# A change to a kernel

A Trainium2 kernel in Tile. Each change is traced through the code before it is run; then its result is given, and at the end why.

## The inputs

The reference program's inputs, by name, type and shape:

~~~text
x: float32 [1, 2048, 256]
ctx_1024: float32 [1, 1601, 256]
mask_Bx1xSxS2_bf0: bool [1, 1, 2048, 1601]
g_xattn: float32 [2]
g_ffn: float32 [2]
L0_xattn_wq_w: float32 [256, 256]
L0_xattn_wq_b: float32 [256]
L0_xattn_wk_w: float32 [256, 256]
L0_xattn_wk_b: float32 [256]
L0_xattn_wv_w: float32 [256, 256]
L0_xattn_wv_b: float32 [256]
L0_xattn_wo_w: float32 [256, 256]
L0_xattn_wo_b: float32 [256]
L0_xattn_ln_g: float32 [256]
L0_xattn_ln_b: float32 [256]
L0_ffn_w_gate: int32 [768, 256]
L0_ffn_w_up: int32 [768, 256]
L0_ffn_w_down: int32 [256, 768]
L1_xattn_Wq: float32 [256, 256]
L1_xattn_bq: float32 [256]
L1_xattn_Wk: float32 [256, 256]
L1_xattn_bk: float32 [256]
L1_xattn_Wv: float32 [256, 256]
L1_xattn_bv: float32 [256]
L1_xattn_Wo: float32 [256, 256]
L1_xattn_bo: float32 [256]
L1_ffn_gate_w: float32 [64, 256]
L1_ffn_gate_bias: float32 [64]
L1_ffn_Wg: float32 [64, 176, 256]
L1_ffn_Wu: float32 [64, 176, 256]
L1_ffn_Wd: float32 [64, 256, 176]
L1_ffn_Sg: float32 [352, 256]
L1_ffn_Su: float32 [352, 256]
L1_ffn_Sd: float32 [256, 352]
~~~

## The kernel

This version passes the check below. Parts that the changes do not touch are left out, as marked.

~~~python
from contextlib import ExitStack
import concourse.bass as bass
import concourse.tile as tile
from concourse import mybir
from concourse._compat import with_exitstack
F32 = mybir.dt.float32
I32 = mybir.dt.int32
U32 = mybir.dt.uint32
U8 = mybir.dt.uint8
AF = mybir.ActivationFunctionType
ALU = mybir.AluOpType
AX = mybir.AxisListType
PSUM = bass.MemoryType.PSUM
DRAM = bass.MemoryType.DRAM
P = 128
T = 2048
NK = 1601
D = 256
H = 16
HD = 16
TB = 512
NTB = T // TB
NQ = 4
KT = [(i * P, min(P, NK - i * P)) for i in range((NK + P - 1) // P)]
# ... lines 25 to 28 left out
E = 64
NG = 8
TOPG = 4
I = 176
SI = 2 * I
# ... lines 34 to 45 left out
def bc(ap, axis, n):
    x = ap.unsqueeze(axis)
    shape = list(x.shape)
    shape[axis] = n
    return x.to_broadcast(shape)
@with_exitstack
def flamingo_kernel(ctx: ExitStack, tc: tile.TileContext, a: dict, out: bass.AP):
    nc = tc.nc
    cp = ctx.enter_context(tc.tile_pool(name="cp", bufs=1, side="left"))
    small = ctx.enter_context(tc.tile_pool(name="small", bufs=4, side="left"))
    dram = ctx.enter_context(tc.tile_pool(name="dram", bufs=1, space=DRAM))
# ... lines 57 to 59 left out
    xres = cp.tile([P, T // P, D], F32, name="xres")
# ... lines 61 to 63 left out
    swg = cp.tile([P, 2, SI], F32, name="swg")
    swu = cp.tile([P, 2, SI], F32, name="swu")
# ... lines 66 to 78 left out
    nc.scalar.activation(th, rows[:, R_G : R_G + 4], AF.Tanh)
    def row(start, n=D):
        return rows[:, start : start + n]
    def blk(tb):
        return slice(4 * tb, 4 * tb + 4)
    def toks(tb):
        return slice(tb * TB, (tb + 1) * TB)
    def layernorm_pieces(src, dst, table=False):
        st = small.tile([P, 4, 6], F32, tag="st", name="st")
        mv = small.tile([P, 4, 2], F32, tag="mv", name="mv")
        rstd = small.tile([P, 4], F32, tag="rstd", name="rstd")
        shift = None if table else small.tile([P, 4], F32, tag="shift", name="shift")
        def spread(i0):
            for i in range(i0, i0 + 2):
                nc.vector.bn_stats(st[:, i, :], src[:, i, :])
                nc.vector.bn_aggr(mv[:, i, :], st[:, i, :])
        def apply():
            v = small.tile([P, 4], F32, tag="v", name="v")
            y = small.tile([P, 4], F32, tag="y", name="y")
            t = small.tile([P, 4], F32, tag="t", name="t")
            nc.vector.tensor_scalar(v, mv[:, :, 1], EPS, EPS, ALU.add, ALU.max)
            if table:
                nc.scalar.activation(t, v, AF.Sqrt)
                nc.vector.reciprocal(y, t)
                steps = 1
            else:
                nc.vector.tensor_scalar(t.bitcast(I32), v.bitcast(I32), 1, None, ALU.logical_shift_right)
                nc.vector.tensor_scalar(y.bitcast(I32), t.bitcast(I32), -1.0, float(0x5F3759DF), ALU.mult, ALU.add)
                steps = 3
            nc.vector.tensor_scalar(v, v, -0.5, None, ALU.mult)
            for i in range(steps):
                nc.vector.tensor_mul(t, y, y)
                nc.vector.tensor_mul(t, t, v)
                nc.vector.scalar_tensor_tensor(rstd if i == steps - 1 else y, t, 1.5, y, ALU.add, ALU.mult)
            if table:
                for i in range(4):
                    nc.vector.tensor_scalar(
                        dst[:, i, :], src[:, i, :], mv[:, i, 0:1], rstd[:, i : i + 1], ALU.subtract, ALU.mult
                    )
            else:
                nc.vector.scalar_tensor_tensor(shift, mv[:, :, 0], -1.0, rstd, ALU.mult, ALU.mult)
        def write(i0):
            for i in range(i0, i0 + 2):
# ... lines 122 to 131 stand in the diff
        for i in range(4):
            nc.tensor.transpose(ps[:, i * P : (i + 1) * P], src[:, i, k * P : (k + 1) * P], ident)
        if k == 0 and not both:
            nc.vector.tensor_copy(dst[:, k, :], ps)
        else:
            nc.scalar.copy(dst[:, k, :], ps)
    def transpose_block(src, dst, psum):
        for k in range(2):
            transpose_half(src, dst, psum, k)
    xtab = dram.tile([T + P, D], F32, name="xtab")
    lists = dram.tile([(E + 1) * T, 2], F32, name="lists")
    sums = [dram.tile([T + P, D], F32, name=f"sums{j}") for j in range(2)]
# ... lines 144 to 155 left out
    def init_lists(init):
# ... lines 157 to 162 left out
        nc.gpsimd.memset(nothing, 0.0)
        nc.scalar.dma_start(
            lists.rearrange("(e n s) c -> e n (s c)", n=T // P, s=P),
            bc(empty.rearrange("e p c -> e (p c)"), 1, T // P),
        )
# ... lines 168 to 174 stand in the diff
            )
        st = {}
        def choose():
            sc = st["sc"] = tile_([E], "sc")
            nc.vector.tensor_scalar_add(sc, away, 1.0)
            nc.vector.reciprocal(sc, sc)
            choice = st["choice"] = tile_([E], "choice")
            nc.vector.scalar_tensor_tensor(choice, sc, -1e30, bc(row(R_GB, E), 1, g), ALU.max, ALU.add)
            st["top"] = tile_([NG, 8], "top")
            st["masked"] = tile_([E], "masked")
            nc.vector.memset(st["masked"], 0.0)
        def best(i):
            for f in range(NG):
                nc.vector.max(st["top"][:, i, f, :], st["choice"][:, i, f * 8 : (f + 1) * 8])
        def groups():
            top = st["top"]
            gs = tile_([NG], "gs")
            nc.vector.tensor_add(gs, top[:, :, :, 0], top[:, :, :, 1])
            ahead = st["ahead"] = tile_([NG, NG], "ahead")
            tie = tile_([NG, NG], "tie")
            other, own = bc(gs, 2, NG), bc(gs, 3, NG)
            nc.vector.tensor_tensor(ahead, other, own, ALU.is_gt)
            nc.vector.tensor_tensor(tie, other, own, ALU.is_equal)
            nc.vector.tensor_mul(tie, tie, bc(tri, 1, g))
            nc.vector.tensor_add(ahead, ahead, tie)
        def mask():
            rank = tile_([NG], "rank")
            nc.vector.reduce_sum(rank, st["ahead"], axis=AX.X)
            nc.vector.tensor_scalar(rank, rank, float(TOPG), None, ALU.is_lt)
            emask = tile_([E], "emask")
            nc.vector.tensor_copy(emask.rearrange("p i (g e) -> p i g e", e=8), bc(rank, 3, 8))
            nc.vector.copy_predicated(st["masked"], emask.bitcast(U32), st["choice"])
        def eight():
            masked = st["masked"]
            rest = tile_([E], "rest")
            top8 = tile_([8], "top8")
            for i in range(g):
                nc.vector.max(top8[:, i, :], masked[:, i, :])
                nc.vector.match_replace(rest[:, i, :], top8[:, i, :], masked[:, i, :], SENTINEL)
            sel = taken[:, slice(n0, n0 + g), :]
            nc.vector.tensor_tensor(sel, rest, masked, ALU.not_equal)
            w = st["w"] = tile_([E], "w")
            nc.vector.tensor_mul(w, sel, st["sc"])
        def before():
            flat = taken[:, slice(n0, n0 + g), :].rearrange("p i e -> p (i e)")
            ps = psum()
            nc.tensor.matmul(ps[:, : g * E], earlier, flat, start=True, stop=True)
            nc.tensor.matmul(ps[:, g * E : 2 * g * E], ones, flat, start=True, stop=True)
            place = st["place"] = tile_([E], "place")
# ... lines 224 to 226 left out
        def places():
            place = st["place"]
            nc.vector.tensor_mul(place, place, taken[:, slice(n0, n0 + g), :])
            at = st["at"] = tile_([8], "at")
            for i in range(g):
                nc.vector.max(at[:, i, :], place[:, i, :])
            slot = st["slot"] = tile_([8], "slot", I32)
            nc.vector.tensor_scalar(slot, at, -1.0, None, ALU.add)
            pair = st["pair"] = tile_([8, 2], "pair")
            nc.gpsimd.iota(
                pair[:, :, :, 0],
                [[P, g], [0, 8]],
                base=n0 * P,
# ... lines 240 to 242 left out
        def same():
            eq = st["same"] = tile_([8, E], "same")
            nc.vector.tensor_tensor(eq, bc(st["place"], 2, 8), bc(st["at"], 3, E), ALU.is_equal)
        def own():
            nc.vector.tensor_mul(st["same"], st["same"], bc(st["w"], 2, 8))
        def sort():
            w8 = st["w8"] = tile_([8], "w8")
            nc.vector.reduce_sum(w8, st["same"], axis=AX.X)
        def weights():
            tot = tile_([], "tot")
            nc.vector.reduce_sum(tot, st["w8"], axis=AX.X)
            nc.vector.tensor_scalar_add(tot, tot, 1e-20)
# ... lines 255 to 263 stand in the diff
                    in_=st["pair"][:, i, k, :],
                    in_offset=None,
# ... lines 266 to 285 stand in the diff
        wq1 = att.tile([P, 2, NQ * P], F32, name="wq1")
        wo1 = att.tile([P, NQ, D], F32, name="wo1")
        maxpad = [att.tile([P, 4, P], F32, name=f"maxpad{i}") for i in range(2)]
        nc.gpsimd.memset(Va, 1.0)
        for m in maxpad:
            nc.gpsimd.memset(m, 0.0)
        with tc.tile_pool(name="wA", bufs=1, side="left") as wA, tc.tile_pool(
            name="psA", bufs=6, space=PSUM
        ) as psA:
# ... lines 295 to 300 left out
            def psum():
                return psA.tile([P, TB], F32, tag="ps", name="ps")
            with tc.tile_pool(name="kv", bufs=1, side="left") as kv, tc.tile_pool(
                name="psKV", bufs=1, space=PSUM
            ) as psKV:
                cT = kv.tile([P, 2, NK], F32, name="cT")
                wkv0 = kv.tile([P, 2, 2 * D], F32, name="wkv0")
                wk1 = kv.tile([P, 2, NQ * P], F32, name="wk1")
# ... lines 309 to 315 left out
                for tb in range(NTB):
                    nc.sync.dma_start(
                        xres[:, blk(tb), :], a["x"][toks(tb), :].rearrange("(n p) d -> p n d", p=P)
# ... lines 319 to 324 left out
                nc.sync.dma_start(swg, a["Sg"].rearrange("(k p) i -> p k i", p=P))
                nc.sync.dma_start(swu, a["Su"].rearrange("(k p) i -> p k i", p=P))
                for c, (i0, n) in enumerate(SCH):
                    nc.sync.dma_start(swd[:n, c, :], a["Sd"][i0 : i0 + n, :])
                for tb in range(NTB):
                    mk = kv.tile([P, 4, 1604], U8, tag="mk", name="mk", bufs=1)
                    nc.gpsimd.memset(mk[:, :, NK:1604], 0)
                    nc.gpsimd.dma_start(
                        mk[:, :, :NK], a["mask"][toks(tb), :].rearrange("(n p) s -> p n s", p=P)
# ... lines 334 to 336 left out
                    nc.vector.tensor_scalar(anym, anym, 0.0, SENTINEL, ALU.not_equal, ALU.mult)
                    nc.vector.tensor_scalar(pen[:, blk(tb)], anym, 1e10, None, ALU.mult)
                ktv = [psKV.tile([P, P], F32, name=f"ktv{h}") for h in range(2)]
                def ktv_step(t):
                    ks = KT[t][1]
                    for h in range(2):
                        nc.tensor.matmul(
                            ktv[h],
                            kv0[:ks, t, h * P : (h + 1) * P],
                            kv0[:ks, t, D + h * P : D + (h + 1) * P],
# ... lines 347 to 349 left out
                for t, (k0, ks) in enumerate(KT):
                    ps = psum()
                    for k in range(2):
                        nc.tensor.matmul(
                            ps[:ks, :], cT[:, k, k0 : k0 + ks], wkv0[:, k, :], start=(k == 0), stop=(k == 1)
                        )
                    nc.vector.tensor_add(kv0[:ks, t, :], ps[:ks, :], rows[:ks, R_BKV : R_BKV + 2 * D])
                    ps = psum()
                    for k in range(2):
                        nc.tensor.matmul(
                            ps[:ks, :D], cT[:, k, k0 : k0 + ks], wv1[:, k, :], start=(k == 0), stop=(k == 1)
                        )
                    nc.vector.tensor_add(
                        Va[:ks, t, :, :HD],
# ... lines 364 to 389 left out
            with tc.tile_pool(name="bA", bufs=2, side="left") as bA:
# ... lines 391 to 393 left out
                def project(tb):
                    qT = bA.tile([P, 2, TB], F32, tag="qT", name="qT")
                    cxT = bA.tile([P, 2, TB], F32, tag="cxT", name="cxT")
                    for h in range(2):
                        ps = psum()
                        for k in range(2):
                            nc.tensor.matmul(
                                ps,
                                wq0[:, k, h * P : (h + 1) * P],
                                xnT0[tb][:, k, :],
                                start=(k == 0),
                                stop=(k == 1),
                            )
                        nc.scalar.activation(qT[:, h, :], ps, AF.Identity, bias=bq0[:, h : h + 1])
                    for h in range(2):
                        ps = psum()
                        nc.tensor.matmul(ps, kvm[:, h, :], qT[:, h, :], start=True, stop=True)
                        nc.scalar.copy(cxT[:, h, :], ps)
                    return cxT
                def attend(tb, cxT):
                    y = bA.tile([P, 4, D], F32, tag="yA", name="yA")
                    z = bA.tile([P, 4, D], F32, tag="zA", name="zA", bufs=1)
                    for i in range(4):
# ... lines 417 to 426 left out
                        nc.vector.scalar_tensor_tensor(
                            y[:, i, :], ps[:, :D], pen[:, n : n + 1], row(R_BO0), ALU.add, ALU.add
# ... lines 429 to 431 left out
                    nc.vector.tensor_mul(z, z, bc(row(R_LNG), 1, 4))
                    nc.vector.tensor_add(z, z, bc(row(R_LNB), 1, 4))
                    nc.vector.scalar_tensor_tensor(
                        xres[:, blk(tb), :], z, th[:, 0:1], xres[:, blk(tb), :], ALU.mult, ALU.add
                    )
                def norm2(tb):
                    xn = bA.tile([P, 4, D], F32, tag="yA", name="xn2")
                    layernorm(xres[:, blk(tb), :], xn)
                    xnT = bA.tile([P, 2, TB], F32, tag="xnT", name="xnT2", bufs=3)
                    transpose_block(xn, xnT, psum)
                    return xnT
                def gate_up(xnT):
                    hT = []
                    for c in range(NHC):
                        pg, pu = psum(), psum()
                        for w, ps in ((wg, pg), (wu, pu)):
                            for k in range(2):
                                nc.tensor.matmul(
                                    ps, w[:, k, c * P : (c + 1) * P], xnT[:, k, :], start=(k == 0), stop=(k == 1)
                                )
                        s = bA.tile([P, TB], F32, tag="sA", name="sA")
                        nc.scalar.activation(s, pg, AF.Silu)
                        h = bA.tile([P, TB], F32, tag="hA", name="hA", bufs=NHC + 2)
                        nc.vector.tensor_mul(h, s, pu)
                        hT.append(h)
                    return hT
                def down(tb, hT):
                    for i in range(4):
                        ps = psum()
# ... lines 461 to 469 left out
                        nc.vector.scalar_tensor_tensor(
                            xres[:, n, :], ps[:, :D], th[:, 1:2], xres[:, n, :], ALU.mult, ALU.add
                        )
                for tb in range(NTB):
                    xn0[tb] = bA.tile([P, 4, D], F32, tag="xn0", name="xn0", bufs=3)
                    layernorm(xres[:, blk(tb), :], xn0[tb])
                    xnT0[tb] = bA.tile([P, 2, TB], F32, tag="xnT", name="xnT0", bufs=3)
                    transpose_block(xn0[tb], xnT0[tb], psum)
                    if tb > 0:
                        attend(tb - 1, project(tb - 1))
                attend(NTB - 1, project(NTB - 1))
                xnT2 = norm2(0)
                for tb in range(NTB):
                    nxt = norm2(tb + 1) if tb + 1 < NTB else None
                    down(tb, gate_up(xnT2))
                    xnT2 = nxt
        cp2 = ctx.enter_context(tc.tile_pool(name="cp2", bufs=1, side="left"))
        xnT4 = cp2.tile([P, 2, T], F32, name="xnT4")
        with tc.tile_pool(name="bB", bufs=2, side="left") as bB, tc.tile_pool(
            name="psS", bufs=3, space=PSUM
        ) as psS, tc.tile_pool(name="psM", bufs=2, space=PSUM) as psM, tc.tile_pool(
            name="psV", bufs=1, space=PSUM
        ) as psV, tc.manual_schedule(engines={nc.tensor.engine, nc.vector.engine, nc.scalar.engine, nc.sync.engine}):
            def psm():
                return psS.tile([P, TB], F32, tag="pss", name="psm")
            def pair():
                return psM.tile([P, 2, TB], F32, tag="psm2", name="psm2")
            def queries(tb, qT):
                xn = bB.tile([P, 4, D], F32, tag="xnB", name="xnB")
                xnT = bB.tile([P, 2, TB], F32, tag="xnTB", name="xnTB", bufs=1)
                def project(q):
                    ps = psm()
                    for k in range(2):
                        nc.tensor.matmul(
                            ps, wq1[:, k, q * P : (q + 1) * P], xnT[:, k, :], start=(k == 0), stop=(k == 1)
                        )
# ... lines 506 to 514 stand in the diff
                    self.q, self.qT = u % NQ, qT
                    self.pad = maxpad[u % 2]
                    self.part = bB.tile([P, 4, 4, 4], F32, tag="part", name="part")
                    self.groups = [(i, c) for i in range(4) for c in range(3)] + [None]
                def mm(self, out, i, j, k0, ks):
                    r = slice(32 * j, 32 * j + 32)
                    nc.tensor.matmul(
                        out,
                        self.qT[r, self.q, i * P : (i + 1) * P],
                        KTa[r, self.q, k0 : k0 + ks],
# ... lines 525 to 527 left out
                def half(self, j0):
                    group = self.groups[0]
                    if j0 == 2:
                        self.groups.pop(0)
                    ps = pair()
                    n = NK - 3 * TB
                    heads = slice(j0, j0 + 2)
                    def job(j):
                        if group is not None:
                            i, c = group
                            self.mm(ps[:, j - j0, :], i, j, c * TB, TB)
                        else:
                            for i in range(4):
                                self.mm(ps[:, j - j0, i * n : (i + 1) * n], i, j, 3 * TB, n)
                    def reduce():
                        if group is not None:
# ... lines 544 to 551 left out
                    return job, reduce
                def alone(self):
                    for j0 in (0, 2):
                        job, reduce = self.half(j0)
                        job(j0)
                        job(j0 + 1)
                        reduce()
                def finish(self):
                    qm = bB.tile([P, TB], F32, tag="qm", name="qm")
                    def reduce():
                        nc.vector.reduce_max(
                            self.pad.rearrange("p i (j r) -> p i j r", r=32)[:, :, :, HD], self.part, axis=AX.X
                        )
                    def turn():
                        ps = psm()
# ... lines 567 to 573 stand in the diff
                    ps = psm()
                    for i in range(4):
                        nc.tensor.matmul(
                            ps[:, 4 * i : 4 * i + 4], av[:, i * P : (i + 1) * P], sel[:, 0:P:32], start=True, stop=True
                        )
                    nc.vector.reciprocal(rec, ps[:, :16].rearrange("p (i j) -> p i j", j=4))
                wide = bB.tile([P, 4, 4, 32], F32, tag="wide", name="wide", bufs=1)
                def widen():
                    nc.scalar.copy(wide, bc(rec, 3, 32))
                def scale():
                    ps = psm()
                    for i in range(4):
                        nc.tensor.transpose(
# ... lines 587 to 593 stand in the diff
                    ps = psm()
                    for q in range(NQ):
                        nc.tensor.matmul(
                            ps[:, :D],
                            atT[:, q, i * P : (i + 1) * P],
                            wo1[:, q, :],
                            start=(q == 0),
                            stop=(q == NQ - 1),
                        )
                    nc.vector.tensor_add(t[:, i, :], ps[:, :D], row(R_BO1))
                    if i == 3:
# ... lines 605 to 611 stand in the diff
                aways[tb] = bB.tile([P, 4, E], F32, tag="away", name="away", bufs=1)
                def gate():
                    ps = psm()
                    for i in range(4):
                        n = 4 * tb + i
                        for k in range(2):
                            nc.tensor.matmul(
                                ps[:, i * E : (i + 1) * E],
                                xnT4[:, k, n * P : (n + 1) * P],
                                wgate[:, k, :],
                                start=(k == 0),
                                stop=(k == 1),
                            )
                    nc.scalar.activation(
# ... lines 626 to 652 stand in the diff
                    ps = pair()[:, 0, :]
# ... lines 654 to 660 stand in the diff
                        )
                    def add():
                        nc.vector.scalar_tensor_tensor(
                            o[0][:, i, :], ps[:, :D], th[:, 3:4], xres[:, 4 * tb + i, :], ALU.mult, ALU.add
                        )
                        if i == 3:
                            nc.sync.dma_start(sums[0][toks(tb), :].rearrange("(n p) d -> p n d", p=P), o[0])
                    return add
                return [
                    *[lambda c=c, i0=i0, n=n: up(c, i0, n) for c, (i0, n) in enumerate(SCH)],
                    lambda: None,
                    *[lambda i=i: down(i) for i in range(4)],
                ]
            def tile_table():
                st = {}
                def numbers():
                    cnt = bB.tile([P, E], F32, name="cnt", bufs=1)
                    nc.vector.tensor_sub(cnt, carry, ebase)
                    ps = psm()
                    nc.tensor.matmul(ps[:E, :P], cnt, ones, start=True, stop=True)
                    nt = st["nt"] = bB.tile([E, P], F32, name="nt", bufs=1)
                    nc.vector.tensor_scalar(nt, ps[:E, :P], 0.0, None, ALU.is_gt)
                    for j in range(1, T // S):
                        nc.vector.scalar_tensor_tensor(nt, ps[:E, :P], float(j * S * P), nt, ALU.is_gt, ALU.add)
                def experts():
                    notafter = bB.tile([E, E], F32, name="notafter", bufs=1)
                    nc.vector.tensor_add(notafter, earlier[:E, :E], ident[:E, :E])
                    ps = psm()
                    nc.tensor.matmul(ps[:, :E], st["nt"], notafter, start=True, stop=True)
                    upto = bB.tile([P, E], F32, name="upto", bufs=1)
                    nc.vector.tensor_copy(upto, ps[:, :E])
                    nc.vector.tensor_copy(count, upto[0:1, E - 1 : E])
                    done = bB.tile([P, E], F32, name="done", bufs=1)
                    nc.vector.tensor_scalar(done, upto, pidx, None, ALU.is_le)
                    te = st["te"] = bB.tile([P, 1], F32, name="te", bufs=1)
                    nc.vector.reduce_sum(te, done, axis=AX.X)
                    nc.vector.tensor_mul(done, done, upto)
                    first = bB.tile([P, 1], F32, name="first", bufs=1)
                    nc.vector.reduce_max(first, done, axis=AX.X)
                    at = bB.tile([P, 1], F32, name="at1", bufs=1)
                    nc.vector.tensor_sub(at, pidx, first)
                    nc.vector.scalar_tensor_tensor(at, te, float(T // S), at, ALU.mult, ALU.add)
                    ati = lists_at["ati"] = bB.tile([P, 1], I32, name="ati", bufs=1)
                    nc.vector.tensor_scalar(ati, at, float(E * T // S), None, ALU.min)
                    nc.vector.tensor_scalar(te, te, float(E - 1), None, ALU.min)
                def turn():
# ... lines 707 to 713 stand in the diff
                nc.gpsimd.indirect_dma_start(
                    out=got,
                    out_offset=None,
                    in_=lists.rearrange("(t s) c -> t (s c)", s=S),
                    in_offset=bass.IndirectOffsetOnAxis(ap=lists_at["ati"].bitcast(U32), axis=0),
                )
                gotv = got.rearrange("t (j p c) -> t j p c", p=P, c=2)
                def turn(j, c, dst):
                    ps = psm()
                    nc.tensor.transpose(ps[:, :P], gotv[:, j, :, c], ident)
                    nc.vector.tensor_copy(dst[:, j, :], ps[:, :P])
                return [
                    lambda j=j, c=c, dst=dst: turn(j, c, dst) for c, dst in ((0, ids), (1, rws)) for j in range(NJ)
                ]
            NU = NTB * NQ
            LEAD = 2
            qTs = {}
            def block_queries(tb):
# ... lines 732 to 753 stand in the diff
                ps = psm()
                nc.tensor.matmul(ps[:ks], KTa[r, u % NQ, k0 : k0 + ks], qms[u][r, :], start=True, stop=True)
                es[j] = bB.tile([P, TB], F32, tag="es", name="es", bufs=9)
                nc.scalar.activation(es[j][:ks], ps[:ks], AF.Exp, scale=0.25)
            pvs = {}
            def weighted(u, t, es, half):
                ks = KT[t][1]
                if t == 0 and half == 0:
                    pvs[u] = psV.tile([P, TB], F32, tag="pv", name="pv")
                cs = slice(half * TB // 2, (half + 1) * TB // 2)
                for j in range(4):
                    nc.tensor.matmul(
                        pvs[u][32 * j : 32 * j + 32, cs],
                        Va[:ks, t, 4 * (u % NQ) + j, :],
                        es[j][:ks, cs],
                        start=(t == 0 and half == 0),
                        stop=(t == NKT - 1 and half == 1),
                    )
                if t == NKT - 1 and half == 1:
                    tb, q = divmod(u, NQ)
                    if q == 0:
# ... lines 775 to 798 stand in the diff
                        if ahead is not None:
                            job, reduce = ahead.half(2 * half)
                        score(u, t, sa, es)
                        if job is not None:
                            job(2 * half + 1)
                            job(2 * half)
                            reduce()
                        score(u, t, sb, es)
# ... lines 807 to 834 stand in the diff
    bE = ctx.enter_context(tc.tile_pool(name="bE", bufs=3, side="left"))
    psX = ctx.enter_context(tc.tile_pool(name="psX", bufs=2, space=PSUM))
    psAB = ctx.enter_context(tc.tile_pool(name="psAB", bufs=2, space=PSUM))
    psC = ctx.enter_context(tc.tile_pool(name="psC", bufs=2, space=PSUM))
    psY = ctx.enter_context(tc.tile_pool(name="psY", bufs=2, space=PSUM))
    tiles = {}
# ... lines 841 to 845 left out
    def load(t):
        e = nc.sync.value_load(tes[0:1, t : t + 1], min_val=0, max_val=E - 1)
        wgu = fixed("wgu", t, 6, lambda n: wE.tile([P, 2, 2 * I], F32, name=n, bufs=1))
        for name, c0, i0, n in (("Wg", 0, 0, I), ("Wu", I, IA, I - IA), ("Wu", 2 * I - IA, 0, IA)):
            nc.sync.dma_start(
                wgu[:, :, c0 : c0 + n],
                a[name].rearrange("(k p) i -> p k i", p=P)[:, :, bass.ds(e * I + i0, n)],
# ... lines 853 to 867 left out
    def turn(t, xg):
        ps = fixed("pxt", t, 2, lambda n: psX.tile([P, 2, S], F32, tag="px", name=n))
# ... lines 870 to 875 left out
    def up(t, xT, wgu):
        pab = fixed("pab", t, 2, lambda n: psAB.tile([P, 2, S], F32, tag="pab", name=n))
        pc = fixed("pc", t, 2, lambda n: psC.tile([P, S], F32, tag="pc", name=n))
        for dst, c0, n in ((pab[:IA, 0, :], 0, IA), (pc, IA, P), (pab[:IA, 1, :], 2 * I - IA, IA)):
            for k in range(2):
                nc.tensor.matmul(dst, wgu[:, k, c0 : c0 + n], xT[:, k, :], start=(k == 0), stop=(k == 1))
# ... lines 882 to 884 left out
        nc.scalar.activation(s[:IA, 0, :], pab[:IA, 0, :], AF.Silu)
        nc.scalar.activation(s[:IC, 1, :], pc[:IC], AF.Silu)
# ... lines 887 to 889 left out
    def down(t, h, wd):
        py = fixed("py", t, 2, lambda n: psY.tile([P, NJ, D], F32, tag="py", name=n))
        for j in range(NJ):
            for c, n in enumerate((IA, I - IA)):
# ... lines 894 to 897 left out
        for j in range(NJ):
            nc.vector.tensor_scalar(y[:, j, :], py[:, j, :], rws[:, j, t : t + 1], None, ALU.mult)
            nc.gpsimd.indirect_dma_start(
                out=sums[j],
# ... lines 902 to 904 left out
                compute_op=ALU.add,
            )
    n = nc.values_load(count, min_val=0, max_val=NT)
    with tc.manual_schedule(), ExitStack() as ifs:
        ws, xgs, xTs, hs = {}, {}, {}, {}
# ... lines 910 to 921 left out
    for tb in range(NTB):
# ... lines 923 to 1019 left out
~~~

## The check

Each version is built for the chip and then run in the instruction-level simulator with its race detector on. The run must end, and the outputs must be finite and agree with the reference within bounds. A version can fail by a data race, a semaphore race, a deadlock, NaN or inf, wrong values, a read of memory that it has not written, or a refusal by the build. The simulator fills memory that was never written with NaN and refuses most reads of bytes that still belong to an earlier tile. Tile gives a tile its slot at its first write; tiles of one tag take their slots in the order in which the code first writes them, while other ready work may be reordered; a deadlock over slots is found when the kernel is built.

## Change 1, to the kernel above

~~~diff
--- before.py
+++ after.py
@@ -122,10 +122,10 @@
                 nc.scalar.activation(
                     dst[:, i, :], src[:, i, :], AF.Identity, bias=shift[:, i : i + 1], scale=rstd[:, i : i + 1]
                 )
-        pieces = [lambda: spread(0), lambda: spread(2), apply]
-        return pieces if table else [*pieces, lambda: write(0), lambda: write(2)]
+        pieces = [(1, lambda: spread(0)), (1, lambda: spread(2)), (1, apply)]
+        return pieces if table else [*pieces, (2, lambda: write(0)), (1, lambda: write(2))]
     def layernorm(src, dst):
-        for piece in layernorm_pieces(src, dst, True):
+        for _, piece in layernorm_pieces(src, dst, True):
             piece()
     def transpose_half(src, dst, psum, k, both=False):
         ps = psum()
@@ -168,7 +168,7 @@
         nc.scalar.dma_start(xtab[T:, :], nothing)
         nc.scalar.dma_start(sums[0][T:, :], nothing)
         nc.scalar.dma_start(sums[1].rearrange("(n p) d -> p n d", p=P), bc(nothing, 1, T // P + 1))
-    def route(n0, g, away, pool, psum):
+    def route(n0, g, away, pool, psum, paced):
         def tile_(shape, name, dtype=F32):
             return pool.tile(
                 [P, g, *shape], dtype, tag=name, name=name, bufs=2 if name in ("slot", "pair") else 1
@@ -255,9 +255,15 @@
             rec = tile_([], "rec8")
             nc.vector.reciprocal(rec, tot)
             nc.vector.tensor_scalar(rec, rec, 2.5, th[:, 3:4], ALU.mult, ALU.mult)
-            nc.vector.tensor_mul(st["pair"][:, :, :, 1], st["w8"], bc(rec, 2, 8))
-        def put(i):
-            for k in range(8):
+            st["rec"] = rec
+            if not paced:
+                nc.vector.tensor_mul(st["pair"][:, :, :, 1], st["w8"], bc(rec, 2, 8))
+        def put(i, ks):
+            for k in ks:
+                if paced:
+                    nc.scalar.activation(
+                        st["pair"][:, i, k, 1:2], st["w8"][:, i, k : k + 1], AF.Copy, scale=st["rec"][:, i : i + 1]
+                    )
                 ins = nc.gpsimd.indirect_dma_start(
                     out=lists,
                     out_offset=bass.IndirectOffsetOnAxis(ap=st["slot"][:, i, k : k + 1].bitcast(U32), axis=0),
@@ -266,20 +272,22 @@
                 )
                 tc.declare_no_dep(ins.ins, group="put", reason="slots are distinct")
                 tc.add_to_no_dep_group("put", ins.ins)
-        return [
-            choose,
-            *[lambda i=i: best(i) for i in range(g)],
-            groups,
-            mask,
-            eight,
-            before,
-            places,
-            same,
-            own,
-            sort,
-            weights,
-            *[lambda i=i: put(i) for i in range(g)],
+        main = [
+            (2, choose),
+            *[(1, lambda i=i: best(i)) for i in range(g)],
+            (1, groups),
+            (1, mask),
+            (1, eight),
+            (2, before),
+            (1, places),
+            (1, same),
+            (2, own),
+            (2, sort),
+            (2, weights),
         ]
+        if paced:
+            return main, [(2, lambda i=i, k=k: put(i, [k])) for i in range(g) for k in range(8)]
+        return main + [(1, lambda i=i: put(i, range(8))) for i in range(g)], []
     with tc.tile_pool(name="att", bufs=1, side="right") as att:
         KTa = att.tile([P, NQ, NK], F32, name="KTa")
         Va = att.tile([P, NKT, H, 32], F32, name="Va")
@@ -506,9 +514,9 @@
                     nc.scalar.activation(qT[:, q, :], ps, AF.Identity, bias=bqp[:, q : q + 1])
                 return [
                     *layernorm_pieces(xres[:, blk(tb), :], xn),
-                    lambda: transpose_half(xn, xnT, psm, 0, True),
-                    lambda: transpose_half(xn, xnT, psm, 1, True),
-                    *[lambda q=q: project(q) for q in range(NQ)],
+                    (2, lambda: transpose_half(xn, xnT, psm, 0, True)),
+                    (2, lambda: transpose_half(xn, xnT, psm, 1, True)),
+                    *[(3 if q == 0 else 2, lambda q=q: project(q)) for q in range(NQ)],
                 ]
             class Max:
                 def __init__(self, u, qT):
@@ -567,7 +575,7 @@
                         for i in range(4):
                             nc.tensor.transpose(ps[:, i * P : (i + 1) * P], self.pad[:, i, :], ident)
                         nc.vector.tensor_add(qm, self.qT[:, self.q, :], ps)
-                    return qm, [reduce, turn]
+                    return qm, [(1, reduce), (2, turn)]
             def normalise(q, av, atT):
                 rec = bB.tile([P, 4, 4], F32, tag="rec", name="rec")
                 def sums():
@@ -587,7 +595,7 @@
                             ps[:, i * P : (i + 1) * P], wide[:, i].rearrange("p j r -> p (j r)"), ident
                         )
                     nc.vector.tensor_mul(atT[:, q, :], av, ps)
-                return [sums, widen, scale]
+                return [(2, sums), (2, widen), (2, scale)]
             def finish_block(tb, atT):
                 t = bB.tile([P, 4, D], F32, tag="xnB", name="tB")
                 def project(i):
@@ -605,7 +613,7 @@
                         nc.vector.scalar_tensor_tensor(
                             xres[:, blk(tb), :], t, th[:, 2:3], xres[:, blk(tb), :], ALU.mult, ALU.add
                         )
-                return [lambda i=i: project(i) for i in range(4)]
+                return [(3 if i == 0 else 2, lambda i=i: project(i)) for i in range(4)]
             aways = {}
             def norm4(tb):
                 xn = bB.tile([P, 4, D], F32, tag="xnB", name="xn4")
@@ -626,27 +634,30 @@
                         aways[tb], ps[:, : 4 * E].rearrange("p (i e) -> p i e", e=E), AF.Exp, scale=-1.0
                     )
                     nc.sync.dma_start(xtab[toks(tb), :].rearrange("(n p) d -> p n d", p=P), xn)
+                (_, first), *rest = layernorm_pieces(xres[:, blk(tb), :], xn)
                 return [
-                    *layernorm_pieces(xres[:, blk(tb), :], xn),
-                    lambda: transpose_half(xn, xnT4[:, :, toks(tb)], psm, 0, True),
-                    lambda: transpose_half(xn, xnT4[:, :, toks(tb)], psm, 1, True),
-                    gate,
+                    (2, first),
+                    *rest,
+                    (2, lambda: transpose_half(xn, xnT4[:, :, toks(tb)], psm, 0, True)),
+                    (2, lambda: transpose_half(xn, xnT4[:, :, toks(tb)], psm, 1, True)),
+                    (3, gate),
                 ]
-            def shared(tb):
-                hs = []
+            def shared(tb, hs):
                 o = []
                 def up(c, i0, n):
-                    pg, pu = psm(), psm()
-                    for w, ps in ((swg, pg), (swu, pu)):
+                    ps = pair()
+                    for j, w in enumerate((swg, swu)):
                         for k in range(2):
                             nc.tensor.matmul(
-                                ps[:n], w[:, k, i0 : i0 + n], xnT4[:, k, toks(tb)], start=(k == 0), stop=(k == 1)
+                                ps[:n, j, :], w[:, k, i0 : i0 + n], xnT4[:, k, toks(tb)], start=(k == 0), stop=(k == 1)
                             )
-                    sg = bB.tile([P, TB], F32, tag="es", name="sS", bufs=9)
-                    h = bB.tile([P, TB], F32, tag="es", name="hS", bufs=9)
-                    nc.scalar.activation(sg[:n], pg[:n], AF.Silu)
-                    hs.append(h)
-                    return lambda: nc.vector.tensor_mul(h[:n], sg[:n], pu[:n])
+                    t = hs[:n, 3, :]
+                    nc.scalar.activation(t, ps[:n, 0, :], AF.Tanh, scale=0.5)
+                    def product():
+                        h = hs[:n, c, :]
+                        nc.vector.scalar_tensor_tensor(h, t, 1.0, ps[:n, 0, :], ALU.add, ALU.mult)
+                        nc.vector.scalar_tensor_tensor(h, h, 0.5, ps[:n, 1, :], ALU.mult, ALU.mult)
+                    return product
                 def down(i):
                     if i == 0:
                         o.append(bB.tile([P, 4, D], F32, tag="xnB", name="oS"))
@@ -654,7 +665,7 @@
                     for c, (i0, n) in enumerate(SCH):
                         nc.tensor.matmul(
                             ps[:, :D],
-                            hs[c][:n, i * P : (i + 1) * P],
+                            hs[:n, c, i * P : (i + 1) * P],
                             swd[:n, c, :],
                             start=(c == 0),
                             stop=(c == len(SCH) - 1),
@@ -707,7 +718,7 @@
                     ps = psm()
                     nc.tensor.transpose(ps[:1, :P], st["te"], ident)
                     nc.vector.tensor_copy(tes, ps[:1, :P])
-                return [numbers, experts, turn]
+                return [(1, numbers), (1, experts), (1, turn)]
             lists_at = {}
             def read_lists():
                 got = bB.tile([P, S * 2], F32, name="got", bufs=1)
@@ -732,22 +743,38 @@
                 qTs[tb] = bB.tile([P, NQ, TB], F32, tag="qTB", name="qTB")
                 return queries(tb, qTs[tb])
             qms = {}
-            for piece in block_queries(0):
+            for _, piece in block_queries(0):
                 piece()
             first = Max(0, qTs[0])
             while first.groups:
                 first.alone()
             qms[0], last = first.finish()
-            for piece in last:
+            for _, piece in last:
                 piece()
             ahead = Max(1, qTs[0])
             for _ in range(LEAD):
                 ahead.alone()
             atTs = {}
-            pieces = []
+            class Chain:
+                def __init__(self):
+                    self.pieces, self.since = [], -99
+                def add(self, pieces):
+                    if not self.pieces:
+                        self.since = slot
+                    self.pieces += pieces
+                def pop(self):
+                    if not self.pieces or slot < self.since + self.pieces[0][0]:
+                        return False
+                    self.since = slot
+                    self.pieces.pop(0)[1]()
+                    return True
+            slot = 0
+            maxima, asking, giving, puts = chains = [Chain() for _ in range(4)]
             def small_stage():
-                if pieces:
-                    pieces.pop(0)()
+                nonlocal slot
+                slot += 1
+                any(chain.pop() for chain in chains[:3])
+                puts.pop()
             def score(u, t, j, es):
                 k0, ks = KT[t]
                 r = slice(32 * j, 32 * j + 32)
@@ -775,24 +802,38 @@
                         atTs[tb] = bB.tile([P, NQ, TB], F32, tag="atT", name="atT", bufs=1)
                     av = bB.tile([P, TB], F32, tag="av", name="av")
                     nc.scalar.copy(av, pvs.pop(u))
-                    pieces.extend(normalise(q, av, atTs[tb]))
+                    giving.add(normalise(q, av, atTs[tb]))
                     if q == NQ - 1:
-                        pieces.extend(finish_block(tb, atTs[tb]) + norm4(tb))
+                        giving.add(finish_block(tb, atTs[tb]) + norm4(tb))
                         for i in range(0, 4, 2):
-                            pieces.extend(route(4 * tb + i, 2, aways[tb][:, i : i + 2, :], bB, psm))
+                            main, later = route(
+                                4 * tb + i, 2, aways[tb][:, i : i + 2, :], bB, psm, tb + 1 < NTB
+                            )
+                            giving.add(main + ([(1, lambda x=later: puts.add(x))] if later else []))
+            late = None
+            def step():
+                nonlocal late
+                rest = steps.pop(0)() if steps else None
+                if late is not None:
+                    late()
+                late = rest
+            steps = []
             before = None
             for u in range(NU):
                 tb, q = divmod(u, NQ)
                 for t in range(NKT):
-                    if t == 1 and q == NQ - 2 and tb + 1 < NTB:
-                        pieces += block_queries(tb + 1)
+                    if t == 6 and q == 1 and tb + 1 < NTB:
+                        asking.add(block_queries(tb + 1))
                     if ahead is not None and not ahead.groups:
                         qms[u + 1], last = ahead.finish()
-                        pieces = last + pieces
+                        maxima.add(last)
                         ahead = None
                         if u + 2 < NU:
-                            assert len(pieces) == 2 or (u + 2) % NQ
+                            assert not asking.pieces or (u + 2) % NQ
                             ahead = Max(u + 2, qTs[(u + 2) // NQ])
+                    if u == NU - 1 and t == 0:
+                        hs = bB.tile([P, NQ, TB], F32, tag="qTB", name="hS")
+                        steps += [step for b in range(NTB - 1) for step in shared(b, hs)]
                     es = {}
                     for half, (sa, sb) in enumerate(((3, 2), (0, 1))):
                         job = None
@@ -807,28 +848,22 @@
                         if before is not None:
                             weighted(*before, half)
                         small_stage()
+                        step()
                     before = (u, t, es)
+                assert not maxima.pieces
             for half in range(2):
                 weighted(*before, half)
-            steps = [step for tb in range(NTB) for step in shared(tb)]
-            pieces += tile_table()
-            late = None
-            def step():
-                nonlocal late
-                rest = steps.pop(0)()
-                if late is not None:
-                    late()
-                late = rest
-            between = {7: 1, 8: 1, 15: 2, 21: 1, 23: 1, 29: 2, 35: 1, 37: 1, 43: 1, 44: 1}
-            assert len(pieces) == 46
-            for n, piece in enumerate(pieces):
+            assert not asking.pieces
+            steps += shared(NTB - 1, hs)
+            between = {7: 1, 8: 1, 15: 1, 23: 1, 29: 1, 37: 1, 43: 1, 44: 1}
+            pieces = puts.pieces + giving.pieces + tile_table()
+            print(len(puts.pieces), len(giving.pieces), len(steps))
+            for n, (_, piece) in enumerate(pieces):
                 piece()
                 for _ in range(between.get(n, 0)):
                     step()
-            while steps:
+            while steps or late is not None:
                 step()
-            if late is not None:
-                late()
             for piece in read_lists():
                 piece()
     wE = ctx.enter_context(tc.tile_pool(name="wE", bufs=6, side="right"))
~~~

### Trace

1. The diff, in order.
 - `layernorm_pieces`: pieces become (gap, function) pairs; no buffers change.
 - `route` gains `paced`. The product into `pair[...,1]` moves from one Vector multiply to a ScalarE activation per put, reading `w8` and `rec8`. `put` takes `ks`. The function returns a main list and a later list.
 - `queries`, `finish`, `normalise`, `finish_block`, `norm4`, `tile_table`: gaps only.
 - `shared`: uses `pair()` (psM, 2 slots) for gate and up, tanh into `hs[:n, 3, :]`, products into `hs[:n, c, :]`.
 - Driver: four chains replace one list. `hs` takes tag `qTB`. `shared` of blocks 0 to 2 runs in unit 15, that of block 3 in the tail with a new `between`.

2. Operands. The tanh reads PSUM and writes SBUF. `scalar_tensor_tensor(h, t, 1.0, ps[:n, 0, :], ...)` has one PSUM tensor, and the second has `ps[:n, 1, :]` alone, which keeps the limit of one PSUM tensor input for VectorE. (1 + tanh(g/2))·g·0.5·u is silu(g)·u. The activation with a [P,1] scale is a legal ScalarE form. These close.

3. Slot `hs`. Tag `qTB` rotates through qTs[0..3], then hS, so with bufs=2 hS takes the slot of qTs[2]. Its readers are Max 8 to 11, all written long before unit 15. This closes.

4. Slot arithmetic. NK = 1601 gives NKT = 13, so 26 calls of `small_stage` per unit. `any(chain.pop() for chain in chains[:3])` pops at most one of maxima, asking, giving; `puts.pop()` runs independently.

5. Who uses `w8` late? `tile_` gives `bufs=2 if name in ("slot", "pair") else 1`, so `w8` and `rec8` have one slot each. A paced put reads `st["w8"][:, i, k : k + 1]` and `st["rec"]`. Previously the only reader of both for this purpose was the multiply inside `weights`, ahead of the second route. The question is whether the second route writes its `w8` before the first route's last put.

6. Block 2, where no `asking` work intrudes, counted from the start of unit 12. Unit 11 ends in `weighted` at t=0, half 1, about slot 2. Normalise costs 2+2+2=6, finish_block 3+2+2+2=9, norm4 2+1+1+2+1+2+2+3=14, so norm4 ends near slot 31. Route 1 main: choose 2, best 1+1, groups 1, mask 1, eight 1, before 2, places 1, same 1, own 2, sort 2, weights 2 = 17, near 48. The `puts.add` piece comes near 49.

7. Route 1 has g=2, so 16 puts with gap 2: first near slot 51, last near slot 81. Route 2 starts directly after the add: its sort comes 15 slots later, near 64, and its weights near 66. At slot 64 about seven of the sixteen puts have been written. Nine further reads of the first `w8` therefore follow the first write of the second `w8`. The two maxima pieces per unit delay giving by only a few slots.

8. Block 0 differs by `asking`, added at unit 5, t=6. It has 5+2+4=11 pieces and can take at most 11 giving slots. Even then sort moves from 15 to about 26 or 28 slots after the add, still before the last put at 32. The overlap exists there as well, though smaller.

9. Does that order block? The second `w8` gets its slot at its first write, `nc.vector.reduce_sum(w8, st["same"], axis=AX.X)`. The only slot is released when every reader of the first `w8` is done, including the late activations. The block is inside `tc.manual_schedule(engines={nc.tensor.engine, nc.vector.engine, nc.scalar.engine, nc.sync.engine})`, so Vector and Scalar keep written order. So everything Vector has after that sum stays behind it.

10. Could Scalar still reach the late puts unaided? Each slot writes two scores: TensorE matmul into `psm`, then Exp on Scalar. TensorE also writes a Max pair per slot through `ahead.half`, from `psM` with bufs=2, released only by Vector's `reduce`. Near slot 64 of block 2 the time is unit 14, slot 12, where Max(15) is still ahead. After at most two more pairs TensorE waits for a `psM` slot, whose release is a Vector reduce behind the blocked sum. Its later score matmuls stop, so Scalar stops at an Exp before the remaining put activations, about 17 slots on. The cycle is: Vector sum → late Scalar puts → Exp → TensorE → pair slot → Vector reduce. Nothing printed breaks it.

11. `pair` and `slot` have two slots. Route 1 of the next block would be the third tile, about 100 slots after the first, while route 1's puts end near 81. Those tags close; `w8` and `rec8` do not.

12. `step()` runs `steps.pop(0)()` before `late()`. Thus up(0) writes tanh of chunk 0 to `hs[:,3,:]`, up(1) overwrites it, and only then does product 0 read it. SI = 352 needs three chunks (128, 128, 96), so products 0 and 1 use the next chunk's tanh. These would be wrong finite values, were the run to get there.

13. Tail. Unit 15 makes 26 calls of `step`, enough for 3·8=24 steps, so only `shared(3)` remains. `between` calls up(0) after piece 7. Any left puts, then normalise 3, finish_block 4 and layernorm 5, precede the transposes of norm4(3), which are at index 12 or later. So up(0) reads `xnT4[:, k, toks(3)]` before anything writes it. This is a read of unwritten or older tile bytes, again only in a run.

14. Weighing. Three faults stand: the slot cycle over `w8`, the early `xnT4` read, and the overwritten tanh. The last two need a running simulation. The slot cycle follows from fixed written order and is found while the kernel is built, so it should come first. The forecast is a deadlock over the single `w8` slot.

Verdict before the run: it deadlocks (chance of passing: 2 in 100).

### Result

The version deadlocked.

~~~text
DeadlockException: Deadlock detected!
Tile pair_6610 (needed by I-6611, InstIota from kernel.py::236) is waiting for a slot of tag 'pair' (without tag= or offset=, a tile's tag is its name) of pool 'bB' (bufs=2); all of that tag's slots are held by pair_4365, pair_4861.
Tile w8_4958 (needed by I-4959, InstTensorReduce from kernel.py::250) is waiting for a slot of tag 'w8' (without tag= or offset=, a tile's tag is its name) of pool 'bB' (bufs=1); all of that tag's slots are held by w8_4535.
Tile psm2_5016 (needed by I-5021, InstMatmult from kernel.py::529) is waiting for a slot of tag 'psm2' (without tag= or offset=, a tile's tag is its name) of pool 'psM' (bufs=2); all of that tag's slots are held by psm2_4960, psm2_4986.
If the tiles on a line above must be live at the same time, raise bufs= for their tag or give some of them another tag.
  line 1051, in kernel: with _tile.TileContext(nc) as tc:
~~~

## Trying a fix

Steps 5 to 11 found it: w8_4958, the second route's sum, waits for w8_4535, which unwritten puts still read; psm2_5016 and pair_6610 stall behind it. Paced puts need two slots each for `w8` and `rec8`.

~~~diff
--- before.py
+++ after.py
@@ -172,5 +172,5 @@
         def tile_(shape, name, dtype=F32):
             return pool.tile(
-                [P, g, *shape], dtype, tag=name, name=name, bufs=2 if name in ("slot", "pair") else 1
+                [P, g, *shape], dtype, tag=name, name=name, bufs=2 if name in ("slot", "pair", "w8", "rec8") else 1
             )
         st = {}
@@ -274,15 +274,15 @@
                 tc.add_to_no_dep_group("put", ins.ins)
         main = [
-            (2, choose),
+            (1, choose),
             *[(1, lambda i=i: best(i)) for i in range(g)],
             (1, groups),
             (1, mask),
             (1, eight),
-            (2, before),
+            (1, before),
             (1, places),
             (1, same),
-            (2, own),
-            (2, sort),
-            (2, weights),
+            (1, own),
+            (1, sort),
+            (1, weights),
         ]
         if paced:
@@ -652,5 +652,5 @@
                                 ps[:n, j, :], w[:, k, i0 : i0 + n], xnT4[:, k, toks(tb)], start=(k == 0), stop=(k == 1)
                             )
-                    t = hs[:n, 3, :]
+                    t = hs[:n, c, :]
                     nc.scalar.activation(t, ps[:n, 0, :], AF.Tanh, scale=0.5)
                     def product():
@@ -856,10 +856,10 @@
             assert not asking.pieces
             steps += shared(NTB - 1, hs)
-            between = {7: 1, 8: 1, 15: 1, 23: 1, 29: 1, 37: 1, 43: 1, 44: 1}
+            between = {15: 1, 21: 1, 23: 1, 29: 1, 35: 1, 37: 1, 43: 1, 44: 1}
             pieces = puts.pieces + giving.pieces + tile_table()
             print(len(puts.pieces), len(giving.pieces), len(steps))
             for n, (_, piece) in enumerate(pieces):
                 piece()
-                for _ in range(between.get(n, 0)):
+                for _ in range(between.get(n + 46 - len(pieces), 0)):
                     step()
             while steps or late is not None:
~~~

Two slots let the second sum start. A hidden cycle follows: counted from unit 4, unit 4's `scale` came at slot 82, after unit 6's `av` copy at 79; five shorter gaps bring it to 76. Tanh now stays in its own chunk (step 12), and `between`, counted from the end, starts `shared(3)` after `gate` (step 13). Another `w8` and `rec8` need little SBUF. Left-out lines and unsimulated paced puts remain the risk. Chance of passing: 77 in 100.

The patched version passed the check.

The run bears out the patch as a whole; no hunk was tested alone, and the patched version was not run on a chip. The second slots for `w8` and `rec8` cure the fault; the paced puts stay. Five route gaps of 2 become 1, which gives up that part of the pacing. The `av` cycle rests on a slot count, not on a message; `bufs=3` for `av` is another place to mend.

## Why change 1 failed

Half of the deciding rule is stated with the check: a tile takes its slot at its first write. The other half is in the code: `tc.manual_schedule` names the tensor, vector and scalar engines, which keep written order. Before the change `weights` read `w8` and `rec8` in one Vector multiply, written ahead of the next route, so one slot was enough.

By count, `av` meets the same rule. With the change's gaps, the third `av` copy on Scalar is written before `widen`, on which the first one's `scale` depends.

On a chip. The build stops while the instructions are being ordered, so no program exists and nothing reaches a chip.

The trace in hindsight. Steps 5 to 7, 9 and 10 decided it. The message does not name the block; the trace worked block 2, but the overlap is there in block 0 too, as step 8 says, so block 0 would stop first. Step 8 is wrong that the overlap is smaller there. Counted from unit 4, route 1's add comes at slot 57; ten of the eleven `asking` pieces are written before it, and the last, at slot 58, falls into a gap. So the second sum still comes 15 slots after the add, with seven of the sixteen puts written, as in block 2.

Step 12's tanh overwrite and step 13's early `xnT4` read stand in the code, but no run reached them; the chunk count rests on the left-out `SCH`. In the patched version tanh goes to `hs[:n, c, :]`, and the first step of `shared(3)` follows piece 15, counted in the last 46 pieces, after `gate` at 14.

Step 14 counts three faults. The slot count gives a fourth, over `av`, which the trace does not look at: the routes and `asking` hold back `normalise` of unit 4 in `giving`, while the `av` copies keep coming once per unit.

To carry over. When a change spreads the last reads of a tile over later stages under a fixed written order, count the stages to the final read against those to the next first write that needs the same slot, which its tag's `bufs` decides. A final read written after that first write deadlocks only if it must itself wait, in its queue or otherwise, for that write or for something behind it. Do it for every tag whose readers wait in the same queue.
